# A change to a kernel

A Trainium2 kernel in raw Bass. Each change is traced through the code before it is run; then its result is given, and at the end why.

## The inputs

From the reference program:

~~~python
kernel_name = 'mk_xattn_seq_d2_seqx_r4_b6f3cc'
~~~

The reference program's inputs, by name, type and shape:

~~~text
x: float32 [8, 512, 256]
ctx_1024: float32 [8, 1601, 256]
mask_SxS_fc0: float32 [512, 512]
L0_xattn_wq: float32 [256, 256]
L0_xattn_wk: float32 [256, 256]
L0_xattn_wv: float32 [256, 256]
L0_xattn_wo: float32 [256, 256]
L0_xattn_bo: float32 [256]
L0_xattn_gq: float32 [256]
L0_xattn_gkv: float32 [256]
L1_xattn_attn_ln_w: float32 [256]
L1_xattn_attn_ln_b: float32 [256]
L1_xattn_q_w: float32 [256, 256]
L1_xattn_q_b: float32 [256]
L1_xattn_k_w: float32 [256, 256]
L1_xattn_v_w: float32 [256, 256]
L1_xattn_v_b: float32 [256]
L1_xattn_o_w: float32 [256, 256]
L1_xattn_o_b: float32 [256]
L1_xattn_cross_ln_w: float32 [256]
L1_xattn_cross_ln_b: float32 [256]
L1_xattn_cq_w: float32 [256, 256]
L1_xattn_cq_b: float32 [256]
L1_xattn_ck_w: float32 [256, 256]
L1_xattn_cv_w: float32 [256, 256]
L1_xattn_cv_b: float32 [256]
L1_xattn_co_w: float32 [256, 256]
L1_xattn_co_b: float32 [256]
L1_xattn_mlp_ln_w: float32 [256]
L1_xattn_mlp_ln_b: float32 [256]
L1_xattn_fc1_w: float32 [1024, 256]
L1_xattn_fc1_b: float32 [1024]
L1_xattn_fc2_w: float32 [256, 1024]
L1_xattn_fc2_b: float32 [256]
~~~

## The kernel

This version passes the check below. Parts that the changes do not touch are left out, as marked.

~~~python
from contextlib import ExitStack
import concourse.bass as bass
import concourse.mybir as mybir
P = 128
B, S, D = 8, 512, 256
H, DH = 16, 16
KV = 1601
F = 1024
GH = 4
NG = H // GH
GW = GH * DH
VH = DH + 1
DC = D // P
FC = F // P
NQT = S // P
KVT = -(-KV // P)
SCALE = DH ** -0.5
EPS_RMS, EPS_LN = 1e-6, 1e-5
# ... lines 19 to 25 stand in the diff
NP = 2
FLAT = GH * NG * KV
ROW_NAMES = ["L0_xattn_gq", "L0_xattn_bo", "L1_xattn_v_b", "L1_xattn_o_b",
             "L1_xattn_cv_b", "L1_xattn_co_b", "L1_xattn_fc2_b"]
COL_NAMES = ["L0_xattn_gq", "L0_xattn_gkv", "L1_xattn_attn_ln_w", "L1_xattn_attn_ln_b",
             "L1_xattn_cross_ln_w", "L1_xattn_cross_ln_b", "L1_xattn_mlp_ln_w", "L1_xattn_mlp_ln_b",
             "L1_xattn_q_b", "L1_xattn_cq_b", "L1_xattn_fc1_b"]
# ... lines 33 to 39 left out
class Count:
    def __init__(self, sems, unit=1, start=1):
        self.sems, self.unit = sems, unit
        self.base, self.per = {}, {}
        self.total = [start] * len(sems)
    def plan(self, stage, uses, times=B):
# ... lines 46 to 49 left out
    def sem(self, k):
        return self.sems[k % len(self.sems)]
    def before(self, stage, b, k):
        s = k % len(self.sems)
        fixed = (self.base[stage][s] + k // len(self.sems)) * self.unit
        return self.sems[s], b * (self.per[stage][s] * self.unit) + fixed
    def done(self, stage, b, k):
        sem, value = self.before(stage, b, k)
        return sem, value + self.unit
# ... lines 59 to 66 left out
        self.rows = [min(P, keys - t * P) for t in range(self.KT)]
        self.max_uses = MAX_ROWS * self.NCH
# ... lines 69 to 71 left out
L0, SELF, CROSS = Stage("L0", 0, KV, False), Stage("self", 1, S, True), Stage("cross", 2, KV, False)
STAGES = (L0, SELF, CROSS)
class Body:
    def __init__(self, st, kind, r=0):
        self.st, self.kind, self.r = st, kind, r
# ... lines 77 to 90 left out
        if self.tail_st is not None:
            items = self.tail_st.tail
            if kind == "end":
                at = [0] * len(items)
            elif st.KT > 4:
                at = [n for n in range(1, st.steps) if n % 3 == 1 and not self.small[n]]
            else:
                at = [1, 2, 3, 4, 5, 8, 9, 10, 11, 12, 13, 14, 15]
# ... lines 99 to 127 left out
def build(nc, a, out):
    ctx = ExitStack()
    with ctx:
# ... lines 131 to 133 left out
        def sems(name, n=1, unit=1):
            counts.append(Count([ctx.enter_context(nc.semaphore(f"{name}{i}" if n > 1 else name)) for i in range(n)], unit))
            return counts[-1]
        def sem(name):
            return ctx.enter_context(nc.semaphore(name))
# ... lines 139 to 151 left out
        w_names = ["L0_xattn_wq", "L0_xattn_wk", "L0_xattn_wv", "L0_xattn_wo",
# ... lines 153 to 156 left out
        mask_q = sb("mask_q", [P, NQT, S])
        mask_k = sb("mask_k", [P, S // P, S])
        x_res = sb("x_res", [P, NQT, D])
        x_new = sb("x_new", [P, NQT, D])
        x_hat = sb("x_hat", [P, NQT, D])
# ... lines 162 to 165 left out
        proj = sb("proj", [P, 2, S])
        parts = sb("parts", [P, 2, 3, S], BF16)
        rows = sb("rows", [P, len(ROW_NAMES), D])
        row = {n: rows[:, i] for i, n in enumerate(ROW_NAMES)}
        cols = sb("cols", [P, len(COL_NAMES), DC])
        col = {n: cols[:, i] for i, n in enumerate(COL_NAMES[:-1])}
        fc1_b = sb("fc1_b", [P, FC])
        q_bias = sb("q_bias", [P, 2, DC])
        ident = sb("ident", [P, P])
        ident_b = sb("ident_b", [P, P], BF16)
        neg_half = sb("neg_half", [P, KVT + NQT])
        NTT = KVT + NQT
# ... lines 178 to 180 left out
        rstd = sb("rstd", [P, NTT])
        part_max = sb("part_max", [P, GH * NQT * 4])
        neg_max = sb("neg_max", [P, GH * NQT])
        max_parts = sb("max_parts", [P, MR * GH * NQT], BF16)
        max_rows = sb("max_rows", [MR * GH * NQT, P], BF16)
        junk = sb("junk", [P, MB, S], BF16)
        recip = sb("recip", [P, NQT, GH])
        f32_flat = keys_flat[:, :].bitcast(F32)
        c_tok = f32_flat[:, 0:KVT * D].rearrange("p (t d) -> p t d", t=KVT)
        at = KVT * D
# ... lines 191 to 200 stand in the diff
        o_ps = psum[:, 6]
        small = psum[:, 7]
        def tok(dr, b):
            return dr[bass.ds(b, 1)].rearrange("b (t p) d -> p (b t) d", p=P)
        def staged(t, r=P):
            return v_stage[0:r, :, t, :, 0:DH]
# ... lines 207 to 212 stand in the diff
        ident_made = sem("ident_made")
        bias_made = sem("bias_made")
        consts_set = sem("consts_set")
        norm_step = sems("norm_step")
        rstd_made = sems("rstd_made")
        hat_made = sems("hat_made")
        big_full = sems("bank_full", 8)
        turned = sems("turned")
        proj_made = sems("proj_made", 2)
        rest_step = sems("rest_step", 2)
        rest_made = sems("rest_made", 2)
        parts_made = sems("parts_made", 2)
        parts_stored = sems("parts_stored", 2, 16)
        v_made = sems("v_made")
        v_stored = sems("v_stored", unit=16)
        xn_made = sems("xn_made")
        xn_stored = sems("xn_stored", unit=16)
        N_LOADS = len(K_PARTS) + len(Q_PARTS) + 1
        group_loaded = sems("group_loaded", NG, 16 * N_LOADS)
        max_rows_loaded = sems("max_rows_loaded", NG, 16 * MR)
        ones_set = sem("ones_set")
        s_full = sems("scores_ready", SB)
        masked_done = sems("masked", SB)
        exp_done = sems("exp_done", SB)
        pv_done = sems("weighted_sum_added", NP)
        m_full = sems("max_scores_ready", MB)
# ... lines 239 to 244 stand in the diff
        o_moved = sems("sums_in_sbuf")
        recip_made = sems("reciprocal_made")
        res_loaded = sems("residual_loaded", unit=16)
        res_made = sems("residual_made")
        x_stored = sems("x_stored", unit=16)
# ... lines 250 to 253 left out
        fc_loaded = sem("fc_weights_loaded")
        h_loaded = sems("h_loaded", unit=16)
        f_full = sems("fc_bank_full", 8)
        gelu_done = sems("gelu_done")
        y_made = sems("y_made")
        waited = {"dve": sem("vector_waited"), "sp": sem("sync_waited")}
        with nc.Block() as block:
            @block.sync
            def _(sp):
# ... lines 263 to 271 left out
        plan = [("turn", c, ts) for c in range(DC) for ts in t_groups]
        plan += [("xturn", c, None) for c in range(DC)]
        splits = []
        for n in range(2):
            for o in range(DC):
                for ch in L0.chunks:
                    splits.append((n, o, ch))
                    plan.append(("key", n, (o, ch)))
            plan += [("value", n, ts) for ts in v_pairs]
            if n == 0:
                for o in range(DC):
                    splits.append(("q", o, (0, S)))
# ... lines 284 to 296 stand in the diff
                reader.append((turned, t))
                t += 1
            elif kind == "value":
                reader.append((v_made, v))
                v += 1
            else:
                reader.append((proj_made, u))
                u += 1
        with nc.Block() as block:
            @block.sync
            def _(sp):
                def load_tokens(b):
                    full = (KVT - 1) * P
                    src = a["ctx"][bass.ds(b, 1), 0:full, :].rearrange("b (t p) d -> p (b t) d", p=P)
                    sp.dma_start(c_tok[:, 0:KVT - 1, :], src).then_inc(ctx_loaded.sem(0), 16)
                    rest = a["ctx"][bass.ds(b, 1), full:KV, :].rearrange("b p d -> p (b d)")
                    sp.dma_start(c_tok[0:KV - full, KVT - 1, :], rest).then_inc(ctx_loaded.sem(0), 16)
                    sp.dma_start(x_res[:, :, :], tok(a["x"], b)).then_inc(xin_loaded.sem(0), 16)
                def load_raw(b):
# ... lines 316 to 331 stand in the diff
                        if kind == "xturn" and n == DC - 1:
                            sp.wait_ge(*xn_made.done(A, b, 0))
                            sp.dma_start(tok(x_dram[0], b), x_new[:, :, :]).then_inc(xn_stored.sem(0), 16)
                            if not last:
                                sp.wait_ge(*turned.done(A, b, n_turn - 1))
                                load_tokens(b + 1)
                        if kind in ("key", "query"):
                            sp.wait_ge(*parts_made.done(A, b, u))
                            settle(sp, "sp")
                            j, o, (c0, cw) = splits[u]
                            dst = q_dram[0] if j == "q" else k_dram[kv_jobs[j][0].index]
                            dst = dst[bass.ds(b, 1), :, o * P:(o + 1) * P, c0:c0 + cw].rearrange("b a p t -> p (b a) t")
                            sp.dma_start(dst, parts[:, u % 2, :, 0:cw]).then_inc(parts_stored.sem(u), 16)
                            u += 1
                        if kind == "value" and what is v_pairs[-1]:
                            sp.wait_ge(*v_made.done(A, b, (n + 1) * n_v - 1))
                            dst = v_dram[kv_jobs[n][0].index][bass.ds(b, 1)].rearrange("b g p e -> p (b g) e")
                            sp.dma_start(dst, v_stage[:, :].rearrange("p g t j e -> p g (t j e)")).then_inc(v_stored.sem(0), 16)
                    if not last:
                        sp.wait_ge(*big_full.done(A, b, len(plan) - 1))
                        load_raw(b + 1)
# ... lines 353 to 358 stand in the diff
                    sp.wait_ge(*parts_stored.done(A, B - 1, u))
            @block.gpsimd
            def _(pool):
                nc.gpsimd.memset(ident[:, :], 0.0).then_inc(ident_made, 1)
                nc.gpsimd.memset(ident_b[:, :], 0.0).then_inc(ident_made, 1)
                pool.wait_ge(ident_made, 2)
                for m in (ident, ident_b):
                    nc.gpsimd.affine_select(out=m[:, :], in_=m[:, :], compare_op=ALU.not_equal, fill=1.0, base=0,
                                            pattern=[[-1, P]], channel_multiplier=1).then_inc(ident_made, 1)
# ... lines 368 to 402 stand in the diff
                        last = nc.vector.bn_stats(stats[0:r, t, :], src)
                    last.then_inc(norm_step.sem(0), 1)
                    dve.wait_ge(*norm_step.done(A, b, 0))
                    settle(dve, "dve")
                    for t, src, r in tiles:
                        last = nc.vector.bn_aggr(mean_var[0:r, t, :], stats[0:r, t, :])
                    last.then_inc(norm_step.sem(0), 1)
                    dve.wait_ge(*norm_step.done(A, b, 1))
                    nc.vector.tensor_tensor(spread[:, 0, :], mean_var[:, :, 0], mean_var[:, :, 0], ALU.mult).then_inc(norm_step.sem(0), 1)
# ... lines 412 to 423 stand in the diff
                            cw = splits[u][2][1]
                            f, p = proj[:, u % 2, 0:cw], parts[:, u % 2, :, 0:cw]
                            dve.wait_ge(*proj_made.done(A, b, u))
# ... lines 427 to 432 stand in the diff
                            dve.wait_ge(*big_full.done(A, b, k))
                            if what is v_pairs[0]:
                                dve.wait_ge(*v_stored.before(A, b, n))
                            for i, t in enumerate(what):
                                r = L0.rows[t]
                                dst = staged(t, r)
                                src = by_head(psum[0:r, k % 8, i * D:(i + 1) * D])
                                if bias is None:
                                    last = nc.vector.tensor_copy(dst, src)
                                else:
                                    last = nc.vector.tensor_tensor(dst, src, by_head(bias[0:r]), ALU.add)
# ... lines 444 to 449 stand in the diff
                with act.Fori(0, B) as b:
                    u = 0
                    for k, (kind, n, what) in enumerate(plan):
                        bank = psum[:, k % 8]
                        if kind in ("turn", "xturn"):
                            act.wait_ge(*big_full.done(A, b, k))
                        if kind == "turn":
                            t0, t1 = what[0] * P, min(what[-1] * P + P, KV)
                            nc.scalar.activation(c_norm[:, n, t0:t1], bank[:, 0:t1 - t0], ACT.Copy,
                                                 scale=col["L0_xattn_gkv"][:, n:n + 1]).then_inc(turned.sem(0), 1)
                        if kind == "xturn":
                            nc.scalar.activation(hT[:, n, :], bank[:, :], ACT.Copy,
                                                 scale=col["L0_xattn_gq"][:, n:n + 1]).then_inc(turned.sem(0), 1)
                        if kind in ("key", "query"):
                            cw = splits[u][2][1]
                            act.wait_ge(*big_full.done(A, b, k))
                            act.wait_ge(*parts_stored.before(A, b, u))
                            scale = SCALE if kind == "query" else 1.0
                            nc.scalar.activation(proj[:, u % 2, 0:cw], bank[:, 0:cw], ACT.Copy, scale=scale)
                            nc.scalar.activation(parts[:, u % 2, 0, 0:cw], bank[:, 0:cw], ACT.Copy, scale=scale).then_inc(proj_made.sem(u), 1)
                            u += 1
            @block.tensor
# ... lines 472 to 484 stand in the diff
                        if kind == "turn":
                            pe.wait_ge(*hat_made.done(A, b, what[-1]))
                            for i, t in enumerate(what):
                                r = L0.rows[t]
                                last = nc.tensor.transpose(bank[:, i * P:i * P + r], c_tok[0:r, t, n * P:(n + 1) * P], ident[0:r, 0:r])
                        if kind == "xturn":
                            pe.wait_ge(*hat_made.done(A, b, NTT - 1))
                            for t in range(NQT):
                                last = nc.tensor.transpose(bank[:, t * P:(t + 1) * P], x_hat[:, t, n * P:(n + 1) * P], ident[:, :])
                        if kind == "key" and what == (0, L0.chunks[0]):
                            if n == 0:
                                pe.wait_ge(*turned.done(A, b, DC * len(t_groups) - 1))
                            else:
                                pe.wait_ge(*raw_loaded.done(A, b, 0))
                        if kind == "query" and n == 0:
                            pe.wait_ge(*turned.done(A, b, n_turn - 1))
                        if kind == "key":
                            o, (c0, cw) = what
                            for c in range(DC):
                                last = nc.tensor.matmul(bank[:, 0:cw], kv_jobs[n][1][:, c, o * P:(o + 1) * P],
                                                        kv_jobs[n][3][:, c, c0:c0 + cw], start=c == 0, stop=c == DC - 1)
                        if kind == "query":
                            for c in range(DC):
                                last = nc.tensor.matmul(bank[:, :], w["L0_xattn_wq"][:, c, n * P:(n + 1) * P], hT[:, c, :],
                                                        start=c == 0, stop=c == DC - 1)
                        if kind == "value":
                            for i, t in enumerate(what):
                                r = L0.rows[t]
                                for c in range(DC):
# ... lines 514 to 524 stand in the diff
                            (rest_made, n_split[st.name]), (parts_made, n_split[st.name]), (parts_stored, n_split[st.name]),
                            (v_stored, st is L0)):
                c.plan(st.name, int(uses))
        for c in (small_full, small_free):
            c.plan("start", 1, 1)
            for st in STAGES:
                for kind, times in (("first", 1), ("mid", B - 2), ("last", 1)):
                    c.plan(f"{st.name} {kind}", len(Body(st, kind).order), times)
            c.plan(f"{CROSS.name} end", len(Body(CROSS, "end").order), 1)
        def small_at(count, body, item, done):
            use = body.order.index(item)
# ... lines 536 to 554 left out
        with nc.Block() as block:
            @block.sync
            def _(sp):
                def load_group(st, b, k):
# ... lines 559 to 562 left out
                    loaded = group_loaded.sem(k)
# ... lines 564 to 577 left out
                def stores_done(st, b, all_of_b):
                    at = Count.done if all_of_b else Count.before
# ... lines 580 to 609 left out
                def body(bd):
                    st, KT = bd.st, bd.st.KT
                    if bd.tail_st is not None:
                        sp.wait_ge(*t_step.before(bd.tail_st.name, bd.tail_b, 0))
                        sp.dma_start(x_res[:, :, :], tok(x_dram[bd.tail_st.index], bd.tail_b)).then_inc(res_loaded.sem(0), 16)
                    if bd.kind == "first" and bd.tail_st is not None:
                        stores_done(bd.tail_st, B - 1, False)
                    for i in steps(bd):
                        g, t = divmod(i, KT)
                        to = bd.following(g + 3) if bd.kind != "end" else None
                        if t == 1 and to:
                            if g:
                                sp.wait_ge(*pv_done.done(st.name, bd.b, g * KT - 1))
                            elif bd.kind == "first" and bd.tail_st is not None:
                                sp.wait_ge(*pv_done.done(bd.tail_st.name, B - 1, bd.tail_st.steps - 1))
                            else:
                                sp.wait_ge(*pv_done.before(st.name, bd.b, (st.steps - 1) % NP))
                            if to[0] is not st and g == 1:
                                stores_done(st, B - 2, False)
                            load_group(*to)
                        for kind, item in bd.small[i]:
                            if kind == "tail":
                                store_tail(bd, item)
                            if kind == "max":
# ... lines 634 to 639 stand in the diff
            @block.gpsimd
            def _(pool):
                for g in range(NG):
                    words = keys_flat[PR:PR + MR, g * GH * KV:(g + 1) * GH * KV].bitcast(F32)
                    nc.gpsimd.memset(words, BF16_ONES).then_inc(ones_set, 1)
                pool.wait_ge(ones_set, NG)
                def body(bd):
                    st, b = bd.tail_st, bd.tail_b
                    if st is None:
                        return
                    pool.wait_ge(*res_loaded.done(st.name, b, 0))
                    nc.gpsimd.tensor_tensor(x_res[:, :, :], x_res[:, :, :], out_b[st.name].unsqueeze(1).broadcast_to([P, NQT, D]),
                                            ALU.add).then_inc(res_made.sem(0), 1)
                    pool.wait_ge(*t_step.done(st.name, b, 2))
                    nc.gpsimd.tensor_tensor(rstd[:, 0:NQT], spread[:, 0, 0:NQT], neg_half[:, 0:NQT], ALU.pow).then_inc(t_rstd.sem(0), 1)
                    for u in range(len(tail_splits(st))):
                        pool.wait_ge(*rest_made.done(st.name, b, u))
                        nc.gpsimd.tensor_tensor(parts[:, u % 2, 2, :], proj[:, u % 2, :], parts[:, u % 2, 1, :],
                                                ALU.subtract).then_inc(parts_made.sem(u), 1)
                bodies(pool, body)
            @block.tensor
            def _(pe):
                def group_maxima(to, some):
# ... lines 663 to 668 left out
                    for n in some:
                        r, c = divmod(n, st.NCH)
                        j, qt = divmod(r, NQT)
                        c0, cw = st.chunks[c]
                        use = k * st.max_uses + n
# ... lines 674 to 681 left out
                def scores(st, b, i, heads):
# ... lines 683 to 686 left out
                    for j in heads:
                        use = GH * i + j
# ... lines 689 to 691 left out
                def weighted_sums(st, b, i):
# ... lines 693 to 698 left out
                    for j in range(GH):
                        last = nc.tensor.matmul(o_ps[32 * j:32 * j + VH, :], values[0:r, g, t, j, :],
# ... lines 701 to 740 left out
                def body(bd):
                    for i in steps(bd):
                        to, some = bd.share(i)
                        third = -(-len(some) // 3)
                        if bd.kind != "end":
                            scores(bd.st, bd.b, i, (0, 1))
                            group_maxima(to, some[:third])
                            scores(bd.st, bd.b, i, (2, 3))
                            group_maxima(to, some[third:2 * third])
                        if i:
                            weighted_sums(bd.st, bd.b, i - 1)
                        elif bd.tail_st is not None:
                            weighted_sums(bd.tail_st, bd.tail_b, bd.tail_st.steps - 1)
                        group_maxima(to, some[2 * third:])
                        for kind, item in bd.small[i]:
                            if kind == "tail":
                                tail(bd, item)
                            if kind == "turn":
                                turn_sums(bd, (kind, item), bd.st, bd.b, item)
                            if kind == "max":
                                turn_maxima(bd.following(item), small_at(small_free, bd, (kind, item), False))
                bodies(pe, body)
            @block.scalar
            def _(act):
                def exps(st, b, i, heads):
# ... lines 766 to 768 left out
                    for j in heads:
                        use = GH * i + j
# ... lines 771 to 800 left out
                def body(bd):
                    def tails(items):
                        for kind, item in items:
                            if kind == "tail":
                                tail(bd, item)
                    for i in steps(bd):
                        g, t = divmod(i, bd.st.KT)
                        if bd.kind != "end":
                            exps(bd.st, bd.b, i, (0, 1))
                        if i:
                            tails(bd.small[i - 1][-1:])
                        if bd.kind != "end":
                            exps(bd.st, bd.b, i, (2, 3))
                        if i and t == 0:
                            before = ("turn", g - 2) if g > 1 else ("tail", "turn3")
                            move_sums(bd, bd.st, bd.b, g - 1, before in bd.order and small_at(small_full, bd, before, True))
                        if i == 0 and bd.tail_st is not None:
                            move_sums(bd, bd.tail_st, bd.tail_b, NG - 1, small_full.before(bd.name, bd.r, 0))
                        tails(bd.small[i][:-1])
                    tails(bd.small[i][-1:])
                bodies(act, body)
            @block.vector
            def _(dve):
                def group_maxima(to, some):
                    for n in some:
                        st, b, k = to
                        r, c = divmod(n, st.NCH)
                        c0, cw = st.chunks[c]
                        use = k * st.max_uses + n
                        dve.wait_ge(*m_full.done(st.name, b, use))
# ... lines 831 to 837 left out
                        op.then_inc(m_free.sem(use), 1)
                def split_maxima(to):
                    st, b, k = to
                    end = (k + 1) * st.max_uses
                    for use in range(end - MB, end):
                        dve.wait_ge(*m_free.done(st.name, b, use))
                    n = MAX_ROWS
                    nc.vector.tensor_reduce(neg_max[:, :], part_max[:, 0:st.max_uses].rearrange("p (r c) -> p r c", c=st.NCH),
                                            AX.X, ALU.max, negate=True).then_inc(max_step.sem(0), 1)
# ... lines 847 to 853 stand in the diff
                def add_mask(st, b, i, heads):
                    for j in heads:
                        use = GH * i + j
                        dve.wait_ge(*s_full.done(st.name, b, use))
                        nc.vector.tensor_tensor(s_ps[:, use % SB], s_ps[:, use % SB], mask_k[:, i % st.KT, :],
                                                ALU.add).then_inc(masked_done.sem(use), 1)
                def normalize(bd, item, st, b, g):
                    dve.wait_ge(*small_at(small_full, bd, item, True))
                    v = small[:, :].rearrange("p (t j r) -> p t j r", t=NQT, j=GH)
# ... lines 863 to 865 left out
                    nc.vector.tensor_tensor(dst, v[:, :, :, 0:DH], recip[:, :, :].unsqueeze(3).broadcast_to([P, NQT, GH, DH]),
                                            ALU.mult).then_inc(small_free.sem(0), 1)
                def norm_statistics(bd):
                    st, b = bd.tail_st, bd.tail_b
                    dve.wait_ge(*small_at(small_free, bd, ("tail", "out1"), True))
                    for t in range(NQT):
                        op = nc.vector.bn_stats(stats[:, t, :], x_new[:, t, :])
                    op.then_inc(t_step.sem(0), 1)
                    dve.wait_ge(*t_step.done(st.name, b, 0))
                    settle(dve, "dve")
                    for t in range(NQT):
                        op = nc.vector.bn_aggr(mean_var[:, t, :], stats[:, t, :])
                    op.then_inc(t_step.sem(0), 1)
                    dve.wait_ge(*t_step.done(st.name, b, 1))
                    nc.vector.tensor_scalar(spread[:, 0, 0:NQT], mean_var[:, 0:NQT, 1], EPS_LN, None, ALU.add).then_inc(t_step.sem(0), 1)
                def norm_apply(bd):
                    st, b = bd.tail_st, bd.tail_b
                    dve.wait_ge(*t_rstd.done(st.name, b, 0))
                    for t in range(NQT):
                        nc.vector.tensor_scalar(x_hat[:, t, :], x_new[:, t, :], mean_var[:, t, 0:1], rstd[:, t:t + 1],
                                                ALU.subtract, ALU.mult).then_inc(t_hat.sem(0), 1)
# ... lines 887 to 918 left out
                first = (L0, 0, 0)
# ... lines 920 to 922 left out
                def body(bd):
                    def use_small(items):
                        for kind, item in items:
                            if kind == "tail":
                                tail(bd, item)
                            if kind == "turn":
                                normalize(bd, (kind, item), bd.st, bd.b, item)
                            if kind == "max":
                                move_maxima(small_at(small_full, bd, (kind, item), True))
                    for i in steps(bd):
                        to, some = bd.share(i)
                        third = -(-len(some) // 3)
                        if bd.st.masked and bd.kind != "end":
                            add_mask(bd.st, bd.b, i, (0, 1))
                        group_maxima(to, some[:third])
                        if bd.st.masked and bd.kind != "end":
                            add_mask(bd.st, bd.b, i, (2, 3))
                        if i:
                            use_small(bd.small[i - 1][-1:])
                        if bd.kind != "end" and bd.tail_st is not None and i == bd.step_of(("tail", "out1")) + 2:
                            norm_apply(bd)
                        group_maxima(to, some[third:])
                        if some and some[-1] == to[0].max_uses - 1:
                            split_maxima(to)
                        use_small(bd.small[i][:-1])
                    use_small(bd.small[i][-1:])
                bodies(dve, body)
        M = "mlp"
        N_F = FC + NQT // 2
        for c, uses in ((h_loaded, 1), (res_loaded, 1), (res_made, 1), (x_stored, 1), (f_full, N_F), (gelu_done, FC),
                        (y_made, NQT // 2)):
            c.plan(M, uses)
# ... lines 955 to 962 stand in the diff
                def load_x(b):
                    sp.dma_start(x_res[:, :, :], tok(x_dram[3], b)).then_inc(res_loaded.sem(0), 16)
                load_h(0)
                load_x(0)
                def body(b, last):
                    if not last:
                        sp.wait_ge(*f_full.done(M, b, FC - 1))
                        load_h(b + 1)
                    sp.wait_ge(*y_made.done(M, b, NQT // 2 - 1))
                    sp.dma_start(tok(out, b), x_new[:, :, :]).then_inc(x_stored.sem(0), 16)
                    if not last:
                        load_x(b + 1)
# ... lines 975 to 977 left out
                sp.wait_ge(*x_stored.done(M, B - 1, 0))
            @block.gpsimd
            def _(pool):
# ... lines 981 to 985 left out
            def _(pe):
                pe.wait_ge(fc_loaded, 32)
                with pe.Fori(0, B) as b:
                    pe.wait_ge(*h_loaded.done(M, b, 0))
                    for m in range(FC):
                        pe.wait_ge(*gelu_done.before(M, b, 0))
                        if m < NQT // 2:
                            pe.wait_ge(*y_made.before(M, b, 0))
                        for c in range(DC):
                            last = nc.tensor.matmul(psum[:, m], fc1[:, c, m * P:(m + 1) * P], hT[:, c, :], start=c == 0, stop=c == DC - 1)
                        last.then_inc(f_full.sem(m), 1)
                    for y in range(NQT // 2):
                        pe.wait_ge(*gelu_done.done(M, b, FC - 1))
# ... lines 999 to 1005 stand in the diff
            def _(act):
# ... lines 1007 to 1013 stand in the diff
                    dve.wait_ge(*res_made.done(M, b, 0))
                    dve.wait_ge(*x_stored.before(M, b, 0))
                    for y in range(NQT // 2):
                        dve.wait_ge(*f_full.done(M, b, FC + y))
                        nc.vector.tensor_tensor(x_new[:, 2 * y:2 * y + 2, :], psum[:, y].rearrange("p (t d) -> p t d", t=2),
                                                x_res[:, 2 * y:2 * y + 2, :], ALU.add).then_inc(y_made.sem(0), 1)
_TURNED = [n for n in (
    "L0_xattn_wq", "L0_xattn_wk", "L0_xattn_wv", "L0_xattn_wo", "L1_xattn_q_w", "L1_xattn_k_w", "L1_xattn_v_w",
    "L1_xattn_o_w", "L1_xattn_cq_w", "L1_xattn_ck_w", "L1_xattn_cv_w", "L1_xattn_co_w", "L1_xattn_fc1_w", "L1_xattn_fc2_w")]
# ... lines 1023 to 1050 left out
~~~

## The check

Each version is built for the chip and then run in the instruction-level simulator with its race detector on. The run must end, and the outputs must be finite and agree with the reference within bounds. A version can fail by a data race, a semaphore race, a deadlock, NaN or inf, wrong values, a read of memory that it has not written, or a refusal by the build. The simulator fills memory that was never written with NaN and refuses most reads of bytes that still belong to an earlier tile. The race detector takes semaphore waits and drains, with what follows from them, as order. Queue order serves between TensorE's matmuls and transposes, except in the row-tile case below; on another engine it does not order a compute instruction's write after an earlier compute instruction's read, whatever the distance. It also counts as data races, when nothing orders them, two engines on one PSUM bank and 32-partition quadrant, reads included; two matmuls from different row tiles of one tiling mode into one bank and quadrant; and two Pool instructions in which different Q7 cores both read or both write the same 16 partitions, the cores being counted from each operand's start partition. A wait on an engine's compute instruction covers its earlier compute instructions. Most reads of SBUF or PSUM bytes last written under another tensor's name are refused, padding included.

## Change 1, to the kernel above

~~~diff
--- before.py
+++ after.py
@@ -19,7 +19,7 @@
 K_PARTS = [0, 0, 0, 1, 1, 2]
 Q_PARTS = [0, 1, 2, 0, 1, 0]
 PR = DH * len(K_PARTS)
-MR = 2
+MR = 3
 MAX_ROWS = GH * (S // P)
 SB = 3
 MB = 3
@@ -191,10 +191,9 @@
         c_raw = f32_flat[:, at:at + DC * KV].rearrange("p (c t) -> p c t", c=DC)
         at += DC * KV
         c_norm = f32_flat[:, at:at + DC * KV].rearrange("p (c t) -> p c t", c=DC)
-        fc1 = f32_flat[:, 0:DC * F].rearrange("p (c f) -> p c f", c=DC)
-        fc2 = f32_flat[:, DC * F:DC * F + FC * D].rearrange("p (c d) -> p c d", c=FC)
-        at = DC * F + FC * D
-        h1 = f32_flat[:, at:at + 2 * FC * S // 2].rearrange("p (i c t) -> p i c t", i=1, c=FC)
+        fc1 = mask_q[:, :, :].rearrange("p t k -> p (t k)").rearrange("p (c f) -> p c f", c=DC)
+        fc2 = mask_k[:, :, :].rearrange("p t q -> p (t q)").rearrange("p (c d) -> p c d", c=FC)
+        h1 = f32_flat[:, 0:FC * S].rearrange("p (c t) -> p c t", c=FC)
         psum = ctx.enter_context(nc.psum_tensor("psum", [P, 8, 512], F32))
         s_ps = psum[:, 0:SB]
         m_ps = psum[:, SB:SB + MB]
@@ -207,6 +206,7 @@
         def by_head(ap):
             return ap.rearrange("p (g j d) -> p g j d", g=NG, j=GH)
         constants = sem("constants_loaded")
+        late_constants = sem("late_constants_loaded")
         ctx_loaded = sems("ctx_tokens_loaded", unit=16)
         raw_loaded = sems("ctx_raw_loaded", unit=16)
         xin_loaded = sems("x_loaded", unit=16)
@@ -239,6 +239,8 @@
         m_free = sems("max_taken", MB)
         max_step = sems("max_negated")
         max_first = sems("max_first_part")
+        max_rest = sems("max_rest")
+        max_second = sems("max_second_part")
         max_ready = sems("max_parts_ready")
         small_full = sems("small_bank_full")
         small_free = sems("small_bank_read")
@@ -284,13 +286,18 @@
                     plan.append(("query", o, None))
         n_turn = sum(p[0] in ("turn", "xturn") for p in plan)
         n_v = len(v_pairs)
+        norm_use = len(splits) // 2 + 1
         for c, uses in ((ctx_loaded, 2), (raw_loaded, 1), (xin_loaded, 1), (norm_step, 4), (rstd_made, 1),
                         (hat_made, NTT), (big_full, len(plan)), (turned, n_turn),
                         (proj_made, len(splits)), (rest_step, len(splits)), (rest_made, len(splits)), (parts_made, len(splits)),
                         (parts_stored, len(splits)), (v_made, 2 * n_v), (v_stored, 2), (xn_made, 1), (xn_stored, 1)):
             c.plan("context", uses)
         A = "context"
-        n_const = len(w_names) + len(ROW_NAMES) + len(COL_NAMES) + 2
+        early = [("w", n) for n in ("L0_xattn_wk", "L0_xattn_wv", "L0_xattn_wq", "L1_xattn_ck_w", "L1_xattn_cv_w")]
+        early += [("row", n) for n in ("L0_xattn_gq", "L1_xattn_cv_b")] + [("col", n) for n in ("L0_xattn_gkv", "L0_xattn_gq")]
+        every = [("w", n) for n in w_names] + [("row", n) for n in ROW_NAMES] + [("col", n) for n in COL_NAMES[:-1]]
+        late = [x for x in every if x not in early]
+        n_const, n_late = len(early), len(late) + 3
         reader, u, v, t = [], 0, 0, 0
         for kind, _, _ in plan:
             if kind in ("turn", "xturn"):
@@ -316,16 +323,21 @@
                     src = a["ctx_T"][bass.ds(b, 1)].rearrange("b (c p) t -> p (b c) t", p=P)
                     sp.dma_start(c_raw, src).then_inc(raw_loaded.sem(0), 16)
                 load_tokens(0)
-                for n in w_names:
-                    sp.dma_start(w[n], a[n].rearrange("(c p) o -> p c o", p=P)).then_inc(constants, 16)
-                for n in ROW_NAMES:
-                    sp.dma_start(row[n], a[n].rearrange("(a d) -> a d", a=1).broadcast_to([P, D])).then_inc(constants, 16)
-                for n in COL_NAMES[:-1]:
-                    sp.dma_start(col[n], a[n + "_col"]).then_inc(constants, 16)
-                sp.dma_start(fc1_b[:, :], a["L1_xattn_fc1_b_col"]).then_inc(constants, 16)
-                sp.dma_start(mask_q[:, :, :], a["mask"].rearrange("(t p) k -> p t k", p=P)).then_inc(constants, 16)
-                sp.dma_start(mask_k[:, :, :], a["mask_T"].rearrange("(t p) q -> p t q", p=P)).then_inc(constants, 16)
+                def load_constant(kind, n, loaded):
+                    if kind == "w":
+                        sp.dma_start(w[n], a[n].rearrange("(c p) o -> p c o", p=P)).then_inc(loaded, 16)
+                    if kind == "row":
+                        sp.dma_start(row[n], a[n].rearrange("(a d) -> a d", a=1).broadcast_to([P, D])).then_inc(loaded, 16)
+                    if kind == "col":
+                        sp.dma_start(col[n], a[n + "_col"]).then_inc(loaded, 16)
+                for kind, n in early:
+                    load_constant(kind, n, constants)
                 load_raw(0)
+                for kind, n in late:
+                    load_constant(kind, n, late_constants)
+                sp.dma_start(fc1_b[:, :], a["L1_xattn_fc1_b_col"]).then_inc(late_constants, 16)
+                sp.dma_start(mask_q[:, :, :], a["mask"].rearrange("(t p) k -> p t k", p=P)).then_inc(late_constants, 16)
+                sp.dma_start(mask_k[:, :, :], a["mask_T"].rearrange("(t p) q -> p t q", p=P)).then_inc(late_constants, 16)
                 def stores(b, last):
                     u = 0
                     for kind, n, what in plan:
@@ -353,6 +365,7 @@
                 with sp.Fori(0, B - 1) as b:
                     stores(b, False)
                 stores(B - 1, True)
+                sp.wait_ge(late_constants, 16 * n_late)
                 sp.wait_ge(*xn_stored.done(A, B - 1, 0))
                 sp.wait_ge(*v_stored.done(A, B - 1, 1))
                 for u in (len(splits) - 2, len(splits) - 1):
@@ -368,35 +381,34 @@
                 nc.gpsimd.memset(neg_half[:, :], -0.5).then_inc(consts_set, 1)
                 nc.gpsimd.memset(v_stage[:, :], 1.0).then_inc(consts_set, 1)
                 pool.wait_ge(constants, 16 * n_const)
-                with pool.Fori(0, B) as b:
+                def norm_rstd(b):
                     pool.wait_ge(*norm_step.done(A, b, 3))
                     nc.gpsimd.tensor_tensor(rstd[:, :], spread[:, 1, :], neg_half[:, :], ALU.pow).then_inc(rstd_made.sem(0), 1)
-                    u = 0
-                    for kind, n, _ in plan:
-                        if kind == "xturn" and n == 0:
-                            pool.wait_ge(*hat_made.done(A, b, NTT - 1))
-                            pool.wait_ge(*xn_stored.before(A, b, 0))
-                            nc.gpsimd.tensor_tensor(x_new[:, :, :], x_hat[:, :, :],
-                                                    row["L0_xattn_gq"].unsqueeze(1).broadcast_to([P, NQT, D]),
-                                                    ALU.mult).then_inc(xn_made.sem(0), 1)
-                        if kind in ("key", "query"):
-                            cw = splits[u][2][1]
-                            pool.wait_ge(*rest_made.done(A, b, u))
-                            nc.gpsimd.tensor_tensor(parts[:, u % 2, 2, 0:cw], proj[:, u % 2, 0:cw], parts[:, u % 2, 1, 0:cw],
-                                                    ALU.subtract).then_inc(parts_made.sem(u), 1)
-                            u += 1
+                def body(b, last):
+                    pool.wait_ge(*hat_made.done(A, b, NTT - 1))
+                    pool.wait_ge(*xn_stored.before(A, b, 0))
+                    nc.gpsimd.tensor_tensor(x_new[:, :, :], x_hat[:, :, :], row["L0_xattn_gq"].unsqueeze(1).broadcast_to([P, NQT, D]),
+                                            ALU.mult).then_inc(xn_made.sem(0), 1)
+                    for u in range(len(splits)):
+                        cw = splits[u][2][1]
+                        pool.wait_ge(*rest_made.done(A, b, u))
+                        nc.gpsimd.tensor_tensor(parts[:, u % 2, 2, 0:cw], proj[:, u % 2, 0:cw], parts[:, u % 2, 1, 0:cw],
+                                                ALU.subtract).then_inc(parts_made.sem(u), 1)
+                        if u == norm_use and not last:
+                            norm_rstd(b + 1)
+                norm_rstd(0)
+                pool.wait_ge(constants, 16 * n_const)
+                with pool.Fori(0, B - 1) as b:
+                    body(b, False)
+                body(B - 1, True)
             @block.vector
             def _(dve):
                 nc.vector.memset(mean_var[:, :, :], 1.0).then_inc(bias_made, 1)
-                dve.wait_ge(constants, 16 * n_const)
-                for i, n in enumerate(("L1_xattn_q_b", "L1_xattn_cq_b")):
-                    nc.vector.tensor_scalar(q_bias[:, i, :], col[n], SCALE, None, ALU.mult).then_inc(bias_made, 1)
                 nc.vector.memset(o_ps, 0.0).then_inc(bias_made, 1)
-                dve.wait_ge(bias_made, 4)
-                dve.wait_ge(consts_set, 2)
-                with dve.Fori(0, B) as b:
-                    tiles = [(t, c_tok[0:L0.rows[t], t, :], L0.rows[t]) for t in range(KVT)]
-                    tiles += [(KVT + t, x_res[:, t, :], P) for t in range(NQT)]
+                dve.wait_ge(bias_made, 2)
+                tiles = [(t, c_tok[0:L0.rows[t], t, :], L0.rows[t]) for t in range(KVT)]
+                tiles += [(KVT + t, x_res[:, t, :], P) for t in range(NQT)]
+                def norm_statistics(b):
                     dve.wait_ge(*ctx_loaded.done(A, b, 1))
                     dve.wait_ge(*xin_loaded.done(A, b, 0))
                     for t, src, r in tiles:
@@ -412,12 +424,14 @@
                     dve.wait_ge(*norm_step.done(A, b, 2))
                     nc.vector.scalar_tensor_tensor(out=spread[:, 1, :], in0=spread[:, 0, :], scalar=EPS_RMS, in1=mean_var[:, :, 1],
                                                    op0=ALU.add, op1=ALU.add).then_inc(norm_step.sem(0), 1)
+                def norm_apply(b):
                     dve.wait_ge(*rstd_made.done(A, b, 0))
                     dve.wait_ge(*xn_made.before(A, b, 0))
                     dve.wait_ge(*turned.before(A, b, 0))
                     for t, src, r in tiles:
                         dst = src if t < KVT else x_hat[:, t - KVT, :]
                         nc.vector.tensor_scalar(dst, src, rstd[0:r, t:t + 1], None, ALU.mult).then_inc(hat_made.sem(0), 1)
+                def body(b, last_batch):
                     u = 0
                     for k, (kind, n, what) in enumerate(plan):
                         if kind in ("key", "query"):
@@ -427,6 +441,10 @@
                             nc.vector.tensor_tensor(f, f, p[:, 0, :], ALU.subtract).then_inc(rest_step.sem(u), 1)
                             dve.wait_ge(*rest_step.done(A, b, u))
                             nc.vector.tensor_copy(p[:, 1, :], f).then_inc(rest_made.sem(u), 1)
+                            if u == norm_use and not last_batch:
+                                norm_statistics(b + 1)
+                            if u == norm_use + 2 and not last_batch:
+                                norm_apply(b + 1)
                             u += 1
                         if kind == "value":
                             bias = kv_jobs[n][4]
@@ -444,6 +462,17 @@
                                 if i + 1 < len(what):
                                     continue
                                 last.then_inc(v_made.sem(0), 1)
+                norm_statistics(0)
+                norm_apply(0)
+                dve.wait_ge(constants, 16 * n_const)
+                dve.wait_ge(consts_set, 2)
+                with dve.Fori(0, B - 1) as b:
+                    body(b, False)
+                body(B - 1, True)
+                dve.wait_ge(late_constants, 16 * n_late)
+                for i, n in enumerate(("L1_xattn_q_b", "L1_xattn_cq_b")):
+                    nc.vector.tensor_scalar(q_bias[:, i, :], col[n], SCALE, None, ALU.mult).then_inc(bias_made, 1)
+                dve.wait_ge(bias_made, 4)
             @block.scalar
             def _(act):
                 act.wait_ge(constants, 16 * n_const)
@@ -472,13 +501,12 @@
             def _(pe):
                 pe.wait_ge(constants, 16 * n_const)
                 pe.wait_ge(ident_made, 4)
-                with pe.Fori(0, B) as b:
+                def body(b, before):
                     for k, (kind, n, what) in enumerate(plan):
                         bank = psum[:, k % 8]
-                        if k == 0:
-                            pe.wait_ge(*v_made.before(A, b, 0))
-                            pe.wait_ge(*proj_made.before(A, b, 0))
-                            pe.wait_ge(*proj_made.before(A, b, 1))
+                        if k < 8 and before is not None:
+                            signal, use = reader[max(range(k, len(plan), 8))]
+                            pe.wait_ge(*signal.done(A, before, use))
                         if k >= 8:
                             signal, use = reader[k - 8]
                             pe.wait_ge(*signal.done(A, b, use))
@@ -514,11 +542,14 @@
                                     last = nc.tensor.matmul(bank[0:r, i * D:(i + 1) * D], kv_jobs[n][3][:, c, t * P:t * P + r],
                                                             kv_jobs[n][2][:, c, :], start=c == 0, stop=c == DC - 1)
                         last.then_inc(big_full.sem(k), 1)
+                body(0, None)
+                with pe.Fori(0, B - 1) as before:
+                    body(before + 1, before)
         n_split = {"L0": 4, "self": 2, "cross": 0}
         for st in STAGES:
             for c, uses in ((group_loaded, NG), (max_rows_loaded, NG), (s_full, GH * st.steps), (masked_done, GH * st.steps * st.masked),
                             (exp_done, GH * st.steps), (pv_done, st.steps), (m_full, NG * st.max_uses),
-                            (m_free, NG * st.max_uses), (max_step, NG), (max_first, NG), (max_ready, NG),
+                            (m_free, NG * st.max_uses), (max_step, NG), (max_first, NG), (max_rest, NG), (max_second, NG), (max_ready, NG),
                             (o_moved, NG), (recip_made, NG),
                             (res_loaded, 1), (res_made, 1), (x_stored, 1), (t_step, 3), (t_rstd, 1), (t_hat, NQT),
                             (h_stored, st is CROSS), (proj_made, n_split[st.name]), (rest_step, n_split[st.name]),
@@ -634,6 +665,9 @@
                                 load_max_rows(item % NG, small_at(small_free, bd, (kind, item), True))
                     if bd.kind == "first" and bd.tail_st is not None:
                         stores_done(bd.tail_st, B - 1, True)
+                    if bd.kind == "first" and st is CROSS:
+                        sp.dma_start(fc1, a["L1_xattn_fc1_w"].rearrange("(c p) f -> p c f", p=P)).then_inc(fc_loaded, 16)
+                        sp.dma_start(fc2, a["L1_xattn_fc2_w"].rearrange("(c p) d -> p c d", p=P)).then_inc(fc_loaded, 16)
                     if bd.kind == "end":
                         stores_done(CROSS, B - 1, True)
                 bodies(sp, body)
@@ -847,7 +881,12 @@
                     dve.wait_ge(*max_step.done(st.name, b, k))
                     nc.vector.tensor_copy(max_parts[:, 0:n], neg_max[:, :]).then_inc(max_first.sem(0), 1)
                     dve.wait_ge(*max_first.done(st.name, b, k))
-                    nc.vector.tensor_tensor(max_parts[:, n:2 * n], neg_max[:, :], max_parts[:, 0:n], ALU.subtract).then_inc(max_ready.sem(0), 1)
+                    nc.vector.tensor_tensor(neg_max[:, :], neg_max[:, :], max_parts[:, 0:n], ALU.subtract).then_inc(max_rest.sem(0), 1)
+                    dve.wait_ge(*max_rest.done(st.name, b, k))
+                    nc.vector.tensor_copy(max_parts[:, n:2 * n], neg_max[:, :]).then_inc(max_second.sem(0), 1)
+                    dve.wait_ge(*max_second.done(st.name, b, k))
+                    nc.vector.tensor_tensor(max_parts[:, 2 * n:3 * n], neg_max[:, :], max_parts[:, n:2 * n],
+                                            ALU.subtract).then_inc(max_ready.sem(0), 1)
                 def move_maxima(full):
                     dve.wait_ge(*full)
                     nc.vector.tensor_copy(max_rows[:, :], small[0:MR * MAX_ROWS, 0:P]).then_inc(small_free.sem(0), 1)
@@ -955,8 +994,6 @@
         with nc.Block() as block:
             @block.sync
             def _(sp):
-                sp.dma_start(fc1, a["L1_xattn_fc1_w"].rearrange("(c p) f -> p c f", p=P)).then_inc(fc_loaded, 16)
-                sp.dma_start(fc2, a["L1_xattn_fc2_w"].rearrange("(c p) d -> p c d", p=P)).then_inc(fc_loaded, 16)
                 def load_h(b):
                     sp.dma_start(hT[:, :, :].rearrange("p c t -> p (c t)"),
                                  h_dram[bass.ds(b, 1)].rearrange("b p e -> (b p) e")).then_inc(h_loaded.sem(0), 16)
@@ -999,7 +1036,7 @@
                         for i in range(2):
                             t = 2 * y + i
                             for m in range(FC):
-                                last = nc.tensor.matmul(psum[:, y, i * D:(i + 1) * D], h1[:, 0, m, t * P:(t + 1) * P], fc2[:, m, :],
+                                last = nc.tensor.matmul(psum[:, y, i * D:(i + 1) * D], h1[:, m, t * P:(t + 1) * P], fc2[:, m, :],
                                                         start=m == 0, stop=m == FC - 1)
                         last.then_inc(f_full.sem(FC + y), 1)
             @block.scalar
@@ -1007,7 +1044,7 @@
                 with act.Fori(0, B) as b:
                     for m in range(FC):
                         act.wait_ge(*f_full.done(M, b, m))
-                        nc.scalar.activation(h1[:, 0, m, :], psum[:, m], ACT.Gelu, bias=fc1_b[:, m:m + 1]).then_inc(gelu_done.sem(0), 1)
+                        nc.scalar.activation(h1[:, m, :], psum[:, m], ACT.Gelu, bias=fc1_b[:, m:m + 1]).then_inc(gelu_done.sem(0), 1)
             @block.vector
             def _(dve):
                 with dve.Fori(0, B) as b:
~~~

### Trace

1. Hunks in order.
 - `MR` goes 2→3.
 - `fc1`/`fc2` become views of `mask_q`/`mask_k`; `h1` moves to offset 0 of `f32_flat`.
 - New semaphores: `late_constants`, `max_rest`, `max_second`.
 - Constants split into early and late.
 - SP issues the late loads after `load_raw(0)` and waits for them at block end.
 - Pool: `norm_rstd` and a peeled body.
 - DVE: `norm_statistics(b + 1)` and `norm_apply(b + 1)` move into batch b; `consts_set` and q_bias move.
 - PE: per-bank waits against the previous batch.
 - CROSS first body loads fc weights.
 - `split_maxima` makes three parts.
 - `h1` loses an index.

2. `MR` = 3. `PR` = 16·6 = 96, so the ones go to partitions 96..98, a legal start, and the contraction is 99 ≤ 128. `max_parts` is 48 columns and `max_rows` 48 partitions. `N_LOADS` does not use MR; `max_rows_loaded` uses unit 16·MR. The bodies of `turn_maxima` and `load_max_rows` are left out; the printed shapes follow MR.

3. Views. `mask_q` holds 4·512 = 2048 words; fc1 needs 2·1024 = 2048 and fc2 needs 8·256 = 2048. `h1` needs 4096 words of 25616/2 = 12808. Each view keeps its tensor's name.
 Can the fc loads overwrite masks still being read? SP issues them at the end of CROSS's first body, after waits on `pv_done` of CROSS groups. Those depend on CROSS exps, which follow self's scores and the maxima that DVE took in order. Self's mask reads therefore come earlier in the chain. PE waits `fc_loaded` 32 = two loads.

4. Constants. Early is 5 + 2 + 2 = 9; late adds 3 (fc1_b and two masks). ACT's context scales are the early cols; DVE's value bias is the early row. The q_bias operation waits `late_constants` first, then `bias_made` reaches 4. The earlier wait for 2 is met only by the two memsets, since the other two increments are issued later on the same engine. SP ends its block on 16·n_late.

5. PE banks. For k < 8 the wait is on the reader of the largest plan index congruent to k mod 8 in batch `before`. Batch 0 has none; batch 1 uses before = 0; the last uses before = 6. Every plan kind has a reader entry. For key/query, `proj_made` is on the second ACT read and covers the first. DVE's `o_ps` memset on bank 6 precedes `bias_made` 2, then norm, then `hat_made`, on which PE waits. Closed.

6. DVE pipelining. Splits number 2·2·4 + 2 = 18, if L0 has four chunks, so `norm_use` = 10 and the apply is at 12.
 Can this deadlock? At u = 10 DVE has posted rest_made(10) before `norm_statistics(b + 1)`; Pool posts parts_made(10) before waiting norm_step(b+1, 3). Split 12 needs parts_stored(10), already available. SP loaded tokens b+1 at the last xturn, after `xn_made` and `turned` of b. No cycle.
 WAR on spread: the prior `rstd_made` wait covers it. On `rstd`: norm_step of b+1 follows the batch-b apply on DVE. On c_tok and x_hat: `turned.before` and `xn_made.before` of b+1 cover them. At b = 6 the last prefetch is 7, and `body(B - 1, True)` prefetches nothing.

7. `split_maxima`. Each step waits on its predecessor: max_step, max_first, max_rest, max_second; each is planned NG times per batch. In-place neg_max is read only after `max_rest`. The PE's read of the old `max_parts` is bounded by move_maxima's wait on the small bank. Closed.

8. Removed waits before the Pool pow. Before the change, DVE had `dve.wait_ge(consts_set, 2)` ahead of its loop, so norm_step(0, 3) came after both Pool memsets, and Pool's wait on norm_step ordered `neg_half` too.
 Afterwards DVE runs `norm_statistics(0)` and `norm_apply(0)` first and only then waits on `consts_set`. DVE waits on `bias_made` ahead of those functions, which wait on `ctx_loaded`, `xin_loaded`, `norm_step`, `rstd_made`: none depends on Pool's memsets when norm_step reaches 4.

9. Pool now runs `memset(neg_half[:, :], -0.5).then_inc(consts_set, 1)`, the v_stage memset, `pool.wait_ge(constants, 16 * n_const)`, the wait on norm_step, then `tensor_tensor(rstd, spread[:, 1, :], neg_half[:, :], ALU.pow)`.
 Does any wait close the write-to-read on neg_half? `constants` comes from SP DMAs, whose printed issue needs nothing from Pool. The earlier `ident_made` wait precedes the memset. norm_step comes from DVE, unlinked to `consts_set` by step 8. The Trainium skill's GPSIMD page says consecutive Pool instructions are no barrier and that completion gates only what waits on the semaphore. Each core would do its own 16 partitions in turn, so values would likely survive on the chip, but the detector counts semaphore waits and drains. The same engine's code puts `pool.wait_ge(ident_made, 2)` between memset and affine_select. The pair is left unordered.

10. v_stage: DVE waits `consts_set` 2 before any value item, so that memset is ordered. The added second wait on `constants` is redundant and closes nothing for neg_half.

11. Weighing: everything else traced closes. The unordered memset and pow on `neg_half` in Pool, on the first batch, is met on every schedule. The remaining doubt is whether the detector accepts Pool queue order for a read after a write with one memset between. The forecast is a data race reported on `neg_half`.

Verdict before the run: it fails with a data race (chance of passing: 36 in 100).

### Result

The version failed with a data race.

~~~text
RaceCondition: Single-core race (core 0)
READ(neg_half) without proper synchronization with prior op WRITE(neg_half) which is Pool instruction #10, but this READ is only synchronized with Pool instructions through #6.
Prior Instruction I-431 :  PL Memset out=[dt.float32@neg_half_set:[[17, 128], [1, 17]]] mode=Const constant=3204448256  update:S[consts_set]++1
Current Instruction I-435 :  PL TensorTensor wait:S[norm_step]>=5 out=[dt.float32@rstd_set:[[17, 128], [1, 17]]] in=[dt.float32@spread_set+17:[[34, 128], [1, 17]], dt.float32@neg_half_set:[[17, 128], [1, 17]]] op=AluOpType.pow  update:S[rstd_made]++1
~~~

## Trying a fix

Steps 8 and 9 found it: Pool memset I-431 (#10) writes `neg_half`; Pool pow I-435 reads it after `norm_step` >= 5, which orders Pool only through #6. The repair must supply Pool's own wait on `consts_set` reaching 2 before `norm_rstd(0)`.

~~~diff
--- before.py
+++ after.py
@@ -381,4 +381,5 @@
                 nc.gpsimd.memset(neg_half[:, :], -0.5).then_inc(consts_set, 1)
                 nc.gpsimd.memset(v_stage[:, :], 1.0).then_inc(consts_set, 1)
+                pool.wait_ge(consts_set, 2)
                 pool.wait_ge(constants, 16 * n_const)
                 def norm_rstd(b):
~~~

Both memsets increment `consts_set` and nothing else printed does, so a wait for 2 orders the `neg_half` write before the pow and cannot block. DVE's statistics still start without that wait, as the change intended. No count or space total moves. The remaining risk is a second fault hidden behind this early one, in the prefetch, the mask views or the left-out users of `MR`. Chance of passing: 77 in 100.

The patched version passed the check.

The run confirms that the missing order on `neg_half` was the only fault this check stops at; the patched version was not run on a chip. The patch cures the fault with a real semaphore edge and takes back no line of the change. The wait for 2 also covers the `v_stage` memset, which the pow does not need. Directly before `norm_rstd(0)` would serve as well. The try credits `norm_step` with the order through #6, but before that step DVE waits in the printed lines on nothing that Pool's instructions in this block increment. Counted back from #10, #6 is the `ident_b` memset, which Pool's own `pool.wait_ge(ident_made, 2)` covers. Nor must the wait stand on Pool: DVE's wait on `consts_set` placed ahead of `norm_statistics(0)` would restore the old order, but would hold DVE's statistics back.

## Why change 1 failed

The rule that decides the case is the one the message applies: a read after a write on Pool needs a semaphore wait or a drain, and queue order is not counted.

Before the change the order came from another engine: DVE ran `dve.wait_ge(consts_set, 2)` ahead of its loop, so its `norm_step` increments carried both memsets to Pool.

On a chip the pair is probably harmless. The GPSIMD page says stale reads arise where a Pool instruction reads partitions a different core wrote. Here both operands span the same 128 partitions of one tensor, so each core reads its own share. Not run on a chip.

The trace in hindsight. The forecast of the failing version was right, by the right cause, in steps 8 and 9.

Step 4's count holds when recounted: two memsets and two q_bias operations give 4. Step 8 slips in "when norm_step reaches 4": the count starts at 1, so after four steps the value waited for is 5. Its list of waits also leaves out `xn_made` and `turned`, which `norm_apply` waits on. Neither slip touches its conclusion.

Step 2 rested on left-out bodies of `turn_maxima` and `load_max_rows`; step 6 assumed four chunks in `L0.chunks`. Step 3's chain through the exps also rested on left-out lines. The patched version passed with all of these parts in place, though no run tested one of them alone.

Step 11's doubt, whether the detector accepts Pool queue order for this read, is settled: it does not.

To carry over. When a change moves one engine's work ahead of a semaphore wait, check every pair of accesses that was ordered only through that wait, even a pair that lies wholly on another engine, as here a Pool memset and the pow that reads it.
